# A change to a kernel

A Trainium2 kernel in raw Bass. Each change is traced through the code before it is run; then its result is given, and at the end why.

## The inputs

From the reference program:

~~~python
kernel_name = 'mk_seq_postln_d2_jaxref_r8_b3adc5'
~~~

The reference program's inputs, by name, type and shape:

~~~text
L0_attn_x: float32 [4, 1024, 128]
L0_attn_W_in: float32 [512, 128]
L0_attn_conv_w: float32 [256, 1, 4]
L0_attn_conv_b: float32 [256]
L0_attn_W_x: float32 [33, 256]
L0_attn_W_dt: float32 [256, 1]
L0_attn_b_dt: float32 [256]
L0_attn_A_log: float32 [256, 16]
L0_attn_D_param: float32 [256]
L0_attn_W_out: float32 [128, 256]
L0_ffn_gate_w: float32 [16, 128]
L0_ffn_w_gate_up: float32 [16, 128, 128]
L0_ffn_w_down: float32 [16, 64, 128]
L0_ffn_shared_w_gate: float32 [352, 128]
L0_ffn_shared_w_up: float32 [352, 128]
L0_ffn_shared_w_down: float32 [128, 352]
L0_ffn_shared_gate_w: float32 [1, 128]
L1_attn_W_ih: float32 [80, 128]
L1_attn_W_hh: float32 [80, 20]
L1_attn_b_ih: float32 [80]
L1_attn_b_hh: float32 [80]
L1_attn_W_mu: float32 [3, 20]
L1_attn_b_mu: float32 [3]
L1_attn_W_sig: float32 [1, 20]
L1_attn_b_sig: float32 [1]
L1_ffn_router_w: float32 [4, 128, 4]
L1_ffn_router_b: float32 [4, 4]
L1_ffn_ln_g: float32 [4, 4, 128]
L1_ffn_ln_b: float32 [4, 4, 128]
L1_ffn_w1: float32 [4, 4, 128, 512]
L1_ffn_b1: float32 [4, 4, 512]
L1_ffn_w2: float32 [4, 4, 512, 128]
L1_ffn_b2: float32 [4, 4, 128]
~~~

## The kernel

This version passes the check below. Parts that the changes do not touch are left out, as marked.

~~~python
from contextlib import ExitStack
import concourse.bass as bass
from concourse import mybir
F32 = mybir.dt.float32
BF16 = mybir.dt.bfloat16
ALU = mybir.AluOpType
ACT = mybir.ActivationFunctionType
P = 128
B, T, D = 4, 1024, 128
TAPS = 4
DI, S = 256, 16
NB = DI // P
HALF = 512
NH = T // HALF
CH = 128
NCH = T // CH
CT = B * CH
E0, F0, SH = 16, 64, 352
SB = -(-SH // P)
U0 = E0 * F0 // P + SB
PE_ = 20
L, E1, F1 = 4, 4, 512
FB = F1 // P
EPS = 1e-5
NEVER = -3.0e38
RING = 8
ROWS = 3
def program(nc, A, out):
    with ExitStack() as ctx:
        def sem(name):
            return ctx.enter_context(nc.semaphore(name))
        body(nc, A, ctx, sem, out)
def body(nc, A, ctx, sem, out):
    def sbuf(name, shape, dt=F32):
        return ctx.enter_context(nc.sbuf_tensor(name, shape, dt))
    def psum(name, shape, dt=F32):
        return ctx.enter_context(nc.psum_tensor(name, shape, dt))
    PAD = TAPS - 1
    NS = NB * S
# ... lines 40 to 48 left out
    w_out = sbuf("w_out", [P, NB, P])
# ... lines 50 to 55 left out
    du = sbuf("du", [P, NB, CT])
# ... lines 57 to 65 left out
    rows_dram = nc.dram_tensor("rows_dram", [2, 2, S, CT], F32, kind="Internal").ap()
    comb0_dram = nc.dram_tensor("comb0_dram", [2, E0, CT], F32, kind="Internal").ap()
    comb1_dram = nc.dram_tensor("comb1_dram", [2, E1, CT], F32, kind="Internal").ap()
    w1_dram = nc.dram_tensor("w1_dram", [L * E1, P, F1], F32, kind="Internal").ap()
    ones = sbuf("ones", [P, 1])
    scratch = sbuf("scratch", [P, 1])
    mean_w = sbuf("mean_w", [P, P])
    minus_half = sbuf("minus_half", [P, B])
    w_router0 = sbuf("w_router0", [P, E0])
    w_gate = sbuf("w_gate", [P, U0, P])
    w_up = sbuf("w_up", [P, U0, P])
    w_down = sbuf("w_down", [P, U0, P])
    w_share = sbuf("w_share", [P, 1])
# ... lines 79 to 97 left out
    w_ih = sbuf("w_ih", [P, P])
    w_hh = sbuf("w_hh", [PE_ + 2, P])
    hist = sbuf("hist", [PE_ + 2, 2, B, CH])
# ... lines 101 to 104 left out
    w_mu = sbuf("w_mu", [PE_ + 2, 4])
    w_mub = sbuf("w_mub", [PE_ + 2, 4, P])
    steps = sbuf("steps", [P, 2, 2, CH])
    icol = sbuf("icol", [P, NCH])
    causal = sbuf("causal", [P, CH], BF16)
# ... lines 110 to 130 left out
    w1 = sbuf("w1", [P, E1, F1])
    w2 = sbuf("w2", [P, E1, FB, D])
    w_router1 = sbuf("w_router1", [P, L, E1 + 1])
    mean1 = sbuf("mean1", [P, B])
    b_router1 = sbuf("b_router1", [P, L, B, E1])
    ln_g = sbuf("ln_g", [P, L * E1])
    ln_b = sbuf("ln_b", [P, L * E1])
    b1 = sbuf("b1", [P, L * E1 * FB])
    b1f = sbuf("b1f", [P, L * E1 * FB])
    b2 = sbuf("b2", [P, L * E1])
# ... lines 141 to 153 left out
    p_hid = psum("p_hid", [P, 2, CT])
    p_acc1 = psum("p_acc1", [P, CT])
    p_misc1 = psum("p_misc1", [P, CT])
# ... lines 157 to 183 left out
    mz_taken = sem("m_z_taken")
# ... lines 185 to 189 left out
    dt_taken = sem("m_dt_taken")
# ... lines 191 to 212 left out
    loaded = sem("r_loaded")
    loaded_w = sem("r_loaded_w")
    steps_loaded = [sem(f"a_steps_loaded{k}") for k in range(2)]
    raw_loaded = [sem(f"r_raw_loaded{k}") for k in range(E1)]
    folded = sem("r_folded")
    fold_scaled = sem("r_fold_scaled")
    fold_grown = sem("r_fold_grown")
    fold_mean = sem("r_fold_mean")
# ... lines 221 to 225 left out
    fold_done = sem("r_fold_done")
# ... lines 227 to 296 left out
    NL = L + 1
    UN = E1 * FB
    tile = lambda t, j: t[:, j * P:(j + 1) * P]
    flat = lambda t: t.rearrange("p b t -> p (b t)")
    def norm_pe(nm, n, src, ready, early=None):
# ... lines 302 to 323 left out
    def norm_act(nm, n, centred=None):
        yield
        nc.scalar.wait_ge(nm.centred_done, (n + 1) if centred is None else centred)
        nc.scalar.activation(nm.square[:, :], nm.centred[:, :], ACT.Square).then_inc(nm.square_done, 1)
        yield
        yield
        yield
        yield
    def norm_dve(nm, n, src, ready, dst, means=None):
# ... lines 333 to 346 left out
    def norm_pool(nm, n):
        yield
        yield
        nc.gpsimd.wait_ge(nm.var_taken, n + 1)
        nc.gpsimd.tensor_tensor(nm.rstd[:, :], nm.var[:, :], minus_half[:, :], ALU.pow).then_inc(nm.rstd_done, 1)
        yield
        yield
        yield
# ... lines 355 to 387 left out
    def choose_act(n, arg, tanh_, s_arg, s_tanh):
        nc.scalar.wait_ge(s_arg, n + 1)
        nc.scalar.activation(tanh_[:, :, :], arg[:, :, :], ACT.Tanh).then_inc(s_tanh, 1)
# ... lines 391 to 406 left out
        for _ in range(3):
# ... lines 408 to 475 left out
        for _ in range(3):
# ... lines 477 to 494 left out
        def weigh(u):
            n = q * U0 + u
            if u > 1:
                dve.wait_ge(down_done, n - 1)
            dve.wait_ge(hid_done, n + 1)
            if u < E0 // 2:
                dve.wait_ge(rows0_loaded[u % 2], 32 * (q * (E0 // 4) + u // 2 + 1))
                weight = rows0[:, u % 2, :]
            else:
                dve.wait_ge(share_ready, q + 1)
                weight = share[:, :]
            nc.vector.tensor_tensor(hid0w[:, u % 2, :], hid0[:, :], weight, ALU.mult).then_inc(hidw_done, 1)
# ... lines 507 to 530 left out
    NORM = 5
    LAYER = NORM + UN + 2
    att_slots = lambda q: 19 + q
    past = lambda q: q * (q + 1) // 2
    FOLD = 19 + 3 * U0
    def layer1_pe(q):
# ... lines 537 to 548 left out
        for _ in range(4):
# ... lines 550 to 569 left out
        for _ in range(7):
# ... lines 571 to 577 left out
        def mean_of_two(n):
            pe.wait_ge(g_summed, n * E1 - 1)
            nc.tensor.matmul(p_misc1[:, :], mean_w[:, :], part[:, :], start=True, stop=False, skip_group_check=True)
            pe.wait_ge(g_weighted, n * E1)
            nc.tensor.matmul(p_misc1[:, :], mean_w[:, :], terms[:, (E1 - 1) % 2, :], start=False, stop=True,
                             skip_group_check=True).then_inc(n1.mean_done, 1)
        for l in range(L):
            n = q * L + l
# ... lines 586 to 605 left out
            for v in range(UN + 2):
                if v < UN:
                    if v >= 2:
                        pe.wait_ge(g_gelu, n * UN + v - 1)
                    if v % FB == 0:
                        pe.wait_ge(w1_loaded[v // FB], 16 * (n + 1))
                    nc.tensor.matmul(p_hid[:, v % 2, :], w1[:, v // FB, (v % FB) * P:(v % FB + 1) * P], xhat[:, :],
                                     start=True, stop=True).then_inc(g_h, 1)
                if v == 0:
                    pe.wait_ge(g_comb, n + 1)
# ... lines 616 to 618 left out
                if v >= 2:
                    w = v - 2
                    e, f = w // FB, w % FB
                    pe.wait_ge(g_gelu, n * UN + w + 1)
                    if f == 0:
                        pe.wait_ge(w2_loaded[e], 16 * (n + 1))
# ... lines 625 to 628 left out
                    nc.tensor.matmul((p_misc1, p_acc1)[e % 2][:, :], w2[:, e, f, :], hid1[:, w % 2, :],
                                     start=(f == 0), stop=(f == FB - 1)).then_inc(g_y, 1)
                yield
        yield from norm_pe(n1, q * NL + L, xl[:, L % 2, :], (n1.src_ready, (q + 1) * NL), lambda: mean_of_two((q + 1) * L))
    def layer1_act(q):
        act = nc.scalar
        for _ in range(3):
            yield
        act.wait_ge(mup_done, q * 4 + 4)
        nc.scalar.activation(esig[:, :], p_hid[:, 1, :], ACT.Exp, scale=-1.0).then_inc(esig_done, 1)
        for _ in range(4):
            yield
        for i in range(q + 1):
# ... lines 642 to 648 left out
            act.wait_ge(q_done, past(q) + i + 1)
            nc.scalar.activation(at_w[:, i % 2, :], at_q[:, :], ACT.Exp, scale=-1.0).then_inc(w_done, 1)
            yield
        for _ in range(10):
            yield
        act.wait_ge(x3t_done, q + 1)
        nc.scalar.copy(x3[:, :], p_misc1[:, :]).then_inc(n1.src_ready, 1)
        yield
        for l in range(L):
# ... lines 658 to 670 left out
            for v in range(UN + 2):
                if v < UN:
                    act.wait_ge(g_h, n * UN + v + 1)
                    if v >= 2:
                        act.wait_ge(g_y, n * UN + v - 1)
                    nc.scalar.activation(hid1[:, v % 2, :], p_hid[:, v % 2, :], ACT.Gelu,
                                         bias=b1f[:, l * UN + v:l * UN + v + 1]).then_inc(g_gelu, 1)
                if v == 1:
                    act.wait_ge(g_combT, n + 1)
                    if n:
                        act.wait_ge(g_comb_stored, 16 * n)
                    nc.scalar.copy(combT1[:, :], p_acc1[0:E1, :]).then_inc(g_combT_taken, 1)
                if v == UN and l < L - 1 and q + 3 < NCH:
                    act.preload_act_table(ACT.Exp)
                yield
        yield from norm_act(n1, q * NL + L, q + 1)
    def layer1_dve(q):
        dve = nc.vector
        dve.wait_ge(mup_done, q * 4 + 1)
        nc.vector.tensor_scalar(mw[:, 0, :], p_hid[:, 0, :], 0.0, None, ALU.max).then_inc(mup_taken, 1)
        yield
        dve.wait_ge(mup_done, q * 4 + 2)
# ... lines 693 to 705 left out
        def mu_scan(js):
            for j in js:
                mm = nc.vector.tensor_tensor_scan(mu[:, j, 1:CH + 1], tile(mw[:, 0, :], j), tile(mdrive, j), mu[:, j, 0:1],
                                                  ALU.mult, ALU.add)
            return mm
# ... lines 711 to 717 left out
        nc.vector.tensor_tensor(at_a[:, :].rearrange("p (b t) -> p b t", b=B), mw[:, 1, :].rearrange("p (b t) -> p b t", b=B),
                                steps[:, q % 2, 1:2, :].to_broadcast([P, B, CH]), ALU.mult).then_inc(m_step, 1)
        dve.wait_ge(mu_done, q + 1)
        nc.vector.tensor_tensor(at_b[:, :].rearrange("p (b t) -> p b t", b=B), mu[:, :, 1:CH + 1],
# ... lines 722 to 740 left out
        dve.wait_ge(ss_summed, q + 1)
        nc.vector.tensor_scalar(ss[:, :], p_misc1[:, 0:B], 1e-24, None, ALU.max).then_inc(ss_done, 1)
        yield
        yield
# ... lines 745 to 770 left out
        for _ in range(3):
            yield
        for l in range(L):
# ... lines 774 to 793 left out
            dve.wait_ge(n1.rstd_rows, q * NL + l + 1)
            nc.vector.tensor_tensor(xhat[:, :], src, p_misc1[:, :], ALU.mult).then_inc(n1.out_done, 1)
            yield
            def weigh(e):
                m = n * E1 + e
                dve.wait_ge(g_y, n * UN + (e + 1) * FB)
                dve.wait_ge(g_rows_loaded[e // 2], 16 * (n + 1))
                nc.vector.scalar_tensor_tensor(out=terms[:, e % 2, :], in0=(p_misc1, p_acc1)[e % 2][:, :],
                                               scalar=b2[:, l * E1 + e:l * E1 + e + 1], in1=comb_b[:, e, :],
                                               op0=ALU.add, op1=ALU.mult).then_inc(g_weighted, 1)
            def add(e):
# ... lines 805 to 812 left out
                nc.vector.tensor_tensor(xl[:, (l + 1) % 2, :] if done else part[:, :], part[:, :] if e else first,
                                        terms[:, e % 2, :], ALU.add).then_inc(n1.src_ready if done else g_summed, 1)
                if done:
                    dve.sem_inc(g_summed, 1)
# ... lines 817 to 832 left out
        for _ in range(8):
# ... lines 834 to 860 left out
        for _ in range(5):
# ... lines 862 to 870 left out
    def layer0_pool(q):
        yield
        yield from norm_pool(n0, 2 * q)
        for _ in range(9 + 3 * U0):
            yield
        yield from norm_pool(n0, 2 * q + 1)
    def lstm_pe(i):
        pe = nc.tensor
        pe.wait_ge(h_ready, 2)
        for t in range(CH):
            if i or t:
                pe.wait_ge(h_done, i * CH + t)
            before = hist[:, i % 2, :, t - 1:t] if t else hist[:, 1 - i % 2, :, CH - 1:CH]
            nc.tensor.matmul(gate_bank(i)[:, :, t:t + 1], w_hh[:, :], before,
                             start=False, stop=False, skip_group_check=True).then_inc(gates_done, 1)
            yield
    def lstm_act(i):
        act = nc.scalar
        for t in range(CH):
            n = i * CH + t
            act.wait_ge(gates_done, n + 1)
            gates = gate_bank(i)[0:96, :, t:t + 1].rearrange("p b o -> p (b o)")
            nc.scalar.activation(gates, gates, ACT.Tanh, scale=0.5).then_inc(act_done, 1)
            nc.scalar.activation(cand[:, :], gate_bank(i)[96:128, :, t:t + 1].rearrange("p b o -> p (b o)"), ACT.Tanh)\
                .then_inc(cand_done, 1)
            act.wait_ge(cell_done, n + 1)
            nc.scalar.activation(cell_t[64:64 + PE_, :], cell[32:32 + PE_, :], ACT.Tanh, scale=0.5).then_inc(cell_tanh, 1)
            yield
    def lstm_dve(i):
        dve = nc.vector
        for t in range(CH):
# ... lines 902 to 904 left out
            nc.vector.scalar_tensor_tensor(out=gate(32), in0=gate(32), scalar=1.0,
                                           in1=cell[32:32 + PE_, :], op0=ALU.add, op1=ALU.mult).then_inc(keep_done, 1)
            dve.wait_ge(cand_done, n + 1)
            nc.vector.scalar_tensor_tensor(out=add_c[32:32 + PE_, :], in0=gate(0), scalar=1.0,
                                           in1=cand[0:PE_, :], op0=ALU.add, op1=ALU.mult).then_inc(keep_done, 1)
            dve.wait_ge(keep_done, 2 * n + 2)
            nc.vector.scalar_tensor_tensor(out=cell[32:32 + PE_, :], in0=gate(32), scalar=0.5,
                                           in1=add_c[32:32 + PE_, :], op0=ALU.mult, op1=ALU.add).then_inc(cell_done, 1)
            dve.wait_ge(cell_tanh, n + 1)
            if t == 0 and i > 1:
# ... lines 915 to 919 left out
    PRE = 10
    def mamba_pre_pe(u):
        pe = nc.tensor
        x = lambda k: xin[:, u % 2, :, k:k + CH]
        def taps(j, ks):
            for k in ks:
                mm = nc.tensor.matmul(p_hid[:, 1 - j, :].rearrange("p (b t) -> p b t", b=B), w_tap[:, j, k, :], x(k),
                                      start=(k == 0), stop=(k == TAPS - 1))
            if k == TAPS - 1:
                mm.then_inc(conv_done, 1)
        pe.wait_ge(m_prep, PREP)
        pe.wait_ge(xin_loaded[u % 2], 16 * (u // 2 + 1))
        if u > 3:
            pe.wait_ge(g_gelu, (u - 3) * L * UN)
        if u:
            pe.wait_ge(ssm_taken, u)
# ... lines 936 to 942 left out
        if u:
            pe.wait_ge(xm_done, u)
            pe.wait_ge(dt_taken, u * NB)
        taps(1, (0, 1))
        yield
        taps(1, (2, 3))
        yield
        def z(j, bank):
            nc.tensor.matmul(bank[:, :].rearrange("p (b t) -> p b t", b=B), w_in[:, DI + j * P:DI + (j + 1) * P], x(PAD),
                             start=True, stop=True).then_inc(mz_done, 1)
        if u > 3:
            pe.wait_ge(n1.out_done, (u - 3) * NL)
# ... lines 955 to 963 left out
        pe.wait_ge(ssm_taken, u + 1)
        pe.wait_ge(mz_taken, u * NB + 1)
        for j, bank in ((0, p_hid[:, 0, :]), (1, p_acc1[:, :])):
            nc.tensor.matmul(bank, w_dt[:, j * P:(j + 1) * P], ssm[:, :], start=True, stop=True).then_inc(dt_done, 1)
        yield
        yield
    def mamba_pre_act(u):
        act = nc.scalar
        yield
        yield
        act.wait_ge(conv_done, u * NB + 1)
        if u:
            act.wait_ge(y_begun, u * NB)
        nc.scalar.activation(xd[:, 0, :], p_hid[:, 1, :], ACT.Silu, bias=conv_b[:, 0:1]).then_inc(conv_taken, 1)
        yield
        yield
        yield
        act.wait_ge(conv_done, u * NB + 2)
        nc.scalar.activation(xd[:, 1, :], p_hid[:, 0, :], ACT.Silu, bias=conv_b[:, 1:2]).then_inc(conv_taken, 1)
        yield
        if u:
            act.wait_ge(gated, u * NB)
        act.wait_ge(mz_done, u * NB + 1)
        nc.scalar.activation(zs[:, 0, :], p_acc1[:, :], ACT.Silu).then_inc(mz_taken, 1)
        yield
        act.wait_ge(ssm_done, u + 1)
        if u:
            act.wait_ge(ssm_stored, 16 * u)
        nc.scalar.copy(ssm[:, :], p_hid[0:2 * S + 1, 1, :]).then_inc(ssm_taken, 1)
        yield
        act.wait_ge(mz_done, u * NB + 2)
        nc.scalar.activation(zs[:, 1, :], p_misc1[:, :], ACT.Silu).then_inc(mz_taken, 1)
        yield
        for j, bank in ((0, p_hid[:, 0, :]), (1, p_acc1[:, :])):
            act.wait_ge(dt_done, u * NB + j + 1)
            nc.scalar.activation(t_abs[:, j, :], bank, ACT.Abs, bias=b_dt[:, j:j + 1]).then_inc(dt_abs, 1)
            nc.scalar.activation(flat(delta[:, j, :, :]), bank, ACT.Relu, bias=b_dt[:, j:j + 1]).then_inc(dt_taken, 1)
            yield
    def mamba_pre_sp(u):
        for _ in range(8):
            yield
        nc.sync.wait_ge(ssm_taken, u + 1)
        nc.sync.dma_start(rows_dram[u % 2].rearrange("k s t -> (k s) t"), ssm[0:2 * S, :]).then_inc(ssm_stored, 16)
        yield
        yield
        nc.sync.wait_ge(ssm_stored, 16 * (u + 1))
        for s_ in range(ROWS):
            load_rows(u, s_)
        yield
    def load_rows(u, s_):
        n = u * S + s_
        if n >= ROWS:
            nc.sync.wait_ge(weighed_done, (n - ROWS + 1) * NB)
        nc.sync.dma_start(rows[:, n % ROWS, :, :], rows_dram[u % 2, :, s_, :].rearrange("(o k) t -> o k t", o=1).to_broadcast([P, 2, CT]))\
            .then_inc(rows_loaded[n % ROWS], 16)
    def rows_ready(eng, u, s_):
        n = u * S + s_
        eng.wait_ge(rows_loaded[n % ROWS], 16 * (n // ROWS + 1))
    SOFT = 13
    def mamba_soft_act(u):
        act = nc.scalar
        for j in range(NB):
            act.wait_ge(dt_abs, u * NB + j + 1)
            nc.scalar.activation(t_abs[:, j, :], t_abs[:, j, :], ACT.Exp, scale=-1.0).then_inc(soft_exp, 1)
            yield
        yield
# ... lines 1030 to 1034 left out
        for _ in range(6):
# ... lines 1036 to 1038 left out
        for _ in range(3):
            yield
    def mamba_soft_dve(u):
# ... lines 1042 to 1053 left out
        for j in range(NB):
# ... lines 1055 to 1057 left out
            dve.wait_ge(delta_done, u * NB + j + 1)
            nc.vector.tensor_tensor(du[:, j, :], flat(delta[:, j, :, :]), xd[:, j, :], ALU.mult).then_inc(du_done, 1)
            yield
        for _ in range(3):
# ... lines 1062 to 1064 left out
        for _ in range(5):
# ... lines 1066 to 1088 left out
    def put_drive(u, k):
# ... lines 1090 to 1094 left out
        if n >= 2:
            pool.wait_ge(scan_done, n - 1)
        nc.gpsimd.tensor_tensor(flat(drive[:, n % 2, :, :]), du[:, j, :], rows[:, (u * S + s_) % ROWS, 0, :], ALU.mult).then_inc(driven, 1)
        pool.wait_ge(driven, n + 1)
        pool.wait_ge(kc_done, u + 1)
        first = drive[:, n % 2, :, 0:1].rearrange("p b o -> p (b o)")
        nc.gpsimd.tensor_tensor(first, first, kc[:, j, s_, :], ALU.add).then_inc(drive_done, 1)
    def mamba_scan_pool(u, early):
        pool = nc.gpsimd
        for k in range(NS):
# ... lines 1105 to 1115 left out
            yield
    def mamba_scan_pe(u, early):
        pe = nc.tensor
        def sum_y(k):
            n, j = u * NS + k, k % NB
            pe.wait_ge(weighed_done, n + 1)
            nc.tensor.matmul(p_hid[:, j, :], ident[:, :], weighed[:, n % 2, :], start=False, stop=(k >= NS - NB),
                             skip_group_check=True).then_inc(y_summed, 1)
        for k in range(NS):
            n, j = u * NS + k, k % NB
            if early and k < NB:
                pe.wait_ge(y_begun, u * NB + j + 1)
                if k == 0:
                    pe.wait_ge(dt_taken, (u + 1) * NB)
                nc.tensor.matmul(p_hid[:, j, :], ident[:, :], y[:, j, :], start=True, stop=False, skip_group_check=True)
            if early and k:
# ... lines 1132 to 1134 left out
        if early:
            sum_y(NS - 1)
    def mamba_scan_act(u, early):
        act = nc.scalar
        for k in range(NS):
            n = u * NS + k
            if k:
                save_carry(u, k - 1)
            yield
            yield
    def save_carry(u, k):
        n, s_, j = u * NS + k, k // NB, k % NB
        nc.scalar.wait_ge(scan_done, n + 1)
        nc.scalar.wait_ge(kc_done, u + 1)
        nc.scalar.copy(carry[:, j, s_, :], state[:, n % 2, :, CH - 1:CH].rearrange("p b o -> p (b o)")).then_inc(carried, 1)
    def mamba_scan_dve(u, early):
        dve = nc.vector
        for k in range(NS):
# ... lines 1153 to 1169 left out
            yield
    def mamba_scan_sp(u, early):
        for k in range(NS):
            s_, j = k // NB, k % NB
            if j == 1 and s_ + ROWS - 1 < S and s_:
                load_rows(u, s_ + ROWS - 1)
            yield
            yield
    def decays(u):
        act = nc.scalar
        for k in range(NS):
            n, s_, j = u * NS + k, k // NB, k % NB
            if k < NB:
                act.wait_ge(delta_done, u * NB + j + 1)
            if n >= RING:
                act.wait_ge(scan_done, n - RING + 1)
            nc.scalar.activation(decay[:, n % RING, :, 1:CH], delta[:, j, :, 1:CH], ACT.Exp, scale=a_neg[:, j, s_:s_ + 1])\
                .then_inc(decay_done, 1)
            yield
    def mamba_leave_act(u, early):
        save_carry(u, NS - 1)
        for _ in range(3):
            yield
    def mamba_leave_dve(u, early):
        dve = nc.vector
        dve.wait_ge(y_summed, (u + 1) * NS)
        for j in range(NB):
            nc.vector.tensor_tensor(du[:, j, :], p_hid[:, j, :] if early else y[:, j, :], zs[:, j, :], ALU.mult).then_inc(gated, 1)
        yield
        yield
        dve.wait_ge(out_done, u + 1)
        if u:
            dve.wait_ge(n0.centred_done, 2 * u - 1)
        nc.vector.tensor_tensor(xm[:, :].rearrange("p (b t) -> p b t", b=B), xin[:, u % 2, :, PAD:],
                                (p_acc1[:, :] if early else p_hid[:, 0, :]).rearrange("p (b t) -> p b t", b=B),
                                ALU.add).then_inc(xm_done, 1)
        yield
    def mamba_leave_pe(u, early):
        pe = nc.tensor
        yield
        pe.wait_ge(gated, (u + 1) * NB)
        if u > 2:
            pe.wait_ge(g_gelu, (u - 2) * L * UN)
        for j in range(NB):
            mm = nc.tensor.matmul(p_acc1[:, :] if early else p_hid[:, 0, :], w_out[:, j, :], du[:, j, :],
                                  start=(j == 0), stop=(j == NB - 1))
        mm.then_inc(out_done, 1)
        yield
        yield
    def mamba_leave_sp(u, early):
        yield
        yield
        if u + 2 < NCH:
            nc.sync.wait_ge(xm_done, u + 1)
            load_x(u + 2)
        yield
    def load_x(u):
        nc.sync.dma_start(xin[:, u % 2, :, :], A["xT"][:, :, u * CH - PAD:(u + 1) * CH]).then_inc(xin_loaded[u % 2], 16)
    def fold_pe():
        pe = nc.tensor
        pe.wait_ge(loaded_w, 4 * 16)
        pe.wait_ge(ssm_taken, 3)
        for k in range(L * E1):
            yield
            pe.wait_ge(raw_loaded[k % E1], 16 * (k // E1 + 1))
            for f in range(FB):
                mm = nc.tensor.matmul(p_acc1[:, k * FB + f:k * FB + f + 1], w1[:, k % E1, f * P:(f + 1) * P], ln_b[:, k:k + 1],
                                      start=True, stop=True)
            mm.then_inc(folded, 1)
            for _ in range(2):
                yield
            pe.wait_ge(fold_grown, k + 1)
            if k:
                pe.wait_ge(fold_scaled, k)
            nc.tensor.matmul(p_misc1[:, :], mean_w[:, :], w1[:, k % E1, :], start=True, stop=True).then_inc(fold_mean, 1)
        for _ in range(12):
            yield
    def fold_dve():
        dve = nc.vector
        dve.wait_ge(loaded_w, 4 * 16)
        for k in range(L * E1):
            yield
            yield
            dve.wait_ge(folded, k + 1)
            nc.vector.tensor_scalar(w1[:, k % E1, :], w1[:, k % E1, :], ln_g[:, k:k + 1], None, ALU.mult).then_inc(fold_grown, 1)
            yield
            dve.wait_ge(fold_mean, k + 1)
            nc.vector.tensor_tensor(w1[:, k % E1, :], w1[:, k % E1, :], p_misc1[:, :], ALU.subtract).then_inc(fold_scaled, 1)
        nc.vector.tensor_tensor(b1f[:, :], b1[:, :], p_acc1[:, 0:L * UN], ALU.add).then_inc(fold_done, 1)
        for _ in range(12):
            yield
    def load_raw(k):
        nc.sync.dma_start(w1[:, k % E1, :], A["w1T"][k]).then_inc(raw_loaded[k % E1], 16)
    def fold_sp():
        sp = nc.sync
        for k in range(L * E1):
            yield
            yield
            if k:
                sp.wait_ge(fold_scaled, k)
                sp.dma_start(w1_dram[k - 1], w1[:, (k - 1) % E1, :]).then_inc(fold_stored, 16)
            yield
            if k and k + E1 - 1 < L * E1:
                sp.wait_ge(fold_stored, 16 * k)
                load_raw(k + E1 - 1)
        sp.wait_ge(fold_scaled, L * E1)
        sp.dma_start(w1_dram[L * E1 - 1], w1[:, E1 - 1, :]).then_inc(fold_stored, 16)
        sp.wait_ge(fold_stored, 16 * L * E1)
        for e in range(E1):
            load_w1(0, e)
            load_w2(0, e)
        for _ in range(12):
            yield
    def load_w1(n, e):
        nc.sync.dma_start(w1[:, e, :], w1_dram[(n % L) * E1 + e]).then_inc(w1_loaded[e], 16)
    def load_w2(n, e):
        nc.sync.dma_start(w2[:, e, :, :], A["w2T"][(n % L) * E1 + e]).then_inc(w2_loaded[e], 16)
    def load_steps(q):
        nc.sync.dma_start(steps[:, q % 2, :, :], A["c_steps"][q].rearrange("(o k) t -> o k t", o=1).to_broadcast([P, 2, CH]))\
            .then_inc(steps_loaded[q % 2], 16)
    def layer0_sp(q):
        sp = nc.sync
        for _ in range(12):
# ... lines 1293 to 1309 left out
        for _ in range(12):
            yield
    def layer1_sp(q):
        sp = nc.sync
        for _ in range(att_slots(q)):
# ... lines 1315 to 1318 left out
        for l in range(L):
            n = q * L + l
            for v in range(LAYER):
# ... lines 1322 to 1325 left out
                if w == 2:
# ... lines 1327 to 1329 left out
                    for k in range(2):
                        sp.dma_start(comb_b[:, 2 * k:2 * k + 2, :], comb1_dram[n % 2, 2 * k:2 * k + 2, :].rearrange("(o e) t -> o e t", o=1)
                                     .to_broadcast([P, 2, CT])).then_inc(g_rows_loaded[k], 16)
                e = (w - 6) // FB
                if w >= 6 and (w - 6) % FB == 0 and e < E1 and n + 1 < NCH * L:
                    sp.wait_ge(g_h, n * UN + (e + 1) * FB)
                    load_w1(n + 1, e)
                    sp.wait_ge(g_y, n * UN + (e + 1) * FB)
                    load_w2(n + 1, e)
                yield
            if n + 1 < NCH * L:
                sp.wait_ge(g_y, (n + 1) * UN)
                load_w1(n + 1, E1 - 1)
                load_w2(n + 1, E1 - 1)
        for _ in range(5):
            yield
        sp.wait_ge(n1.out_done, (q + 1) * NL)
        sp.dma_start(out[:, :, q * CH:(q + 1) * CH], result[:, :].rearrange("p (b t) -> p b t", b=B)).then_inc(stored, 16)
    def nothing(n):
        for _ in range(n):
            yield
    SCAN, LEAVE = 2 * NS, 3
    EARLY = 2
    PREP = NB * TAPS + 2
    L0_AT = 1
    BURST = {LAYER - 1: 1, 0: 1, 1: 2, 2: 2, 3: 2}
    def period(i, of, soft):
        lstm = of.get("lstm")
        lstm = lstm(i) if lstm and 0 <= i < NCH else nothing(CH if 0 <= i < NCH else 0)
        layer1 = of["layer1"](i - 1) if i >= 1 else None
        layer0 = of["layer0"](i + 1) if i + 1 < NCH and "layer0" in of else None
        fold = of["fold"]() if i == 0 and "fold" in of else None
        u = i + 2
        early = False
        get = lambda what, n, u, *a: of[what](u, *a) if what in of else nothing(n)
        scan = leave = pre = soft_next = None
        if u < NCH:
            scan, leave = get("scan", SCAN, u, early), get("leave", LEAVE, u, early)
        if u + 1 < NCH:
            pre, soft_next = get("pre", PRE, u + 1), get("soft", SOFT, u + 1)
        burst = of["decays"](u) if u < NCH and "decays" in of else nothing(NS)
        att = att_slots(i - 1) if layer1 else 0
        ends = att + L * LAYER + 5 if layer1 else 0
        done = dict(scan=0, leave=0, fold=0, pre=0, soft=0)
        fold_slots = 3 * L * E1 + 12 + 1
        slot = 0
        def advance(g, what, n):
            if done[what] <= n:
                next(g, None)
                done[what] += 1
        total = max(CH if i < NCH else 0, ends)
        tail = ends - 5
        while slot < total or (u < NCH and done["leave"] <= LEAVE) or (u + 1 < NCH and done["pre"] <= PRE) \
                or (i == 0 and done["fold"] <= fold_slots):
            next(lstm, None)
            o = (slot - att) % LAYER
            if u < NCH and layer1 and att - 1 <= slot < tail - 2:
                for _ in range(BURST.get(o, 0)):
                    next(burst, None)
            if layer1:
                next(layer1, None)
            heavy = layer1 is not None and slot >= att and NORM + 1 <= o < LAYER - 1 and slot < tail
            last = layer1 is not None and att < slot < tail and o == LAYER - 1
            if layer0 and not ((heavy or last) and slot < CH) and slot >= (L0_AT if layer1 else 0):
                next(layer0, None)
            if i == 0:
                advance(fold, "fold", fold_slots) if fold else done.__setitem__("fold", done["fold"] + 1)
            if u + 1 < NCH and done["pre"] > PRE:
                advance(soft_next, "soft", SOFT)
            if u < NCH:
                if soft[1] <= SOFT:
                    next(soft[0], None)
                    soft[1] += 1
                elif layer1 is None:
                    if done["scan"] == 0:
                        for _ in range(6):
                            next(burst, None)
                    elif done["scan"] % 2 == 0:
                        next(burst, None)
                    if done["scan"] <= SCAN:
                        advance(scan, "scan", SCAN)
                elif heavy:
                    advance(scan, "scan", SCAN)
                if slot >= tail and (done["scan"] > SCAN or (layer1 and done["scan"] >= SCAN)) and done["leave"] <= LEAVE:
                    if done["scan"] == SCAN:
                        next(scan, None)
                        done["scan"] += 1
                    advance(leave, "leave", LEAVE)
            if u + 1 < NCH and (slot >= tail if i else done["leave"] > LEAVE - 1 and done["fold"] > fold_slots):
                advance(pre, "pre", PRE)
            slot += 1
        for g in (layer1, layer0):
            for _ in g or ():
                pass
        return [soft_next, done["soft"]]
    def opening(of):
        get = lambda what, u, n, *a: of[what](u, *a) if what in of else nothing(n)
        def unit(u):
            burst = of["decays"](u) if "decays" in of else nothing(NS)
            yield from get("soft", u, SOFT)
            scan = get("scan", u, SCAN, True)
            for k in range(SCAN):
                if k == 0:
                    for _ in range(6):
                        next(burst, None)
                elif k % 2 == 0:
                    next(burst, None)
                next(scan)
                yield
            next(scan, None)
            yield from get("leave", u, LEAVE, True)
            yield from get("pre", u + 1, PRE)
        for _ in get("pre", 0, PRE):
            pass
        for _ in unit(0):
            pass
        second = unit(1)
        layer0 = of["layer0"](0) if "layer0" in of else nothing(0)
        live = [second, layer0]
        while live:
            live = [g for g in live if next(g, live) is not live]
    def whole(of):
        opening(of)
        if "start" in of:
            of["start"]()
        soft = [of["soft"](2) if "soft" in of else nothing(SOFT), 0]
        for i in range(NCH + 1):
            soft = period(i, of, soft)
    with nc.Block() as block:
        @block.sync
        def _(sp):
            for dst, name in ((w_in[:, :], "w_inT"), (conv_b[:, :], "conv_bT"), (w_x[:, :, :], "w_xT"), (w_dt[2 * S:2 * S + 1, :], "w_dtT"),
                              (b_dt[:, :], "b_dtT"), (a_neg[:, :, :], "a_logT"), (d_par[:, :], "d_parT"), (ident[:, :], "c_ident"),
                              (w_out[:, :, :], "w_outT")):
                sp.dma_start(dst, A[name]).then_inc(m_loaded, 16)
            sp.dma_start(y[:, :, :].rearrange("p j t -> p (j t)"),
                         A["conv_wT"].rearrange("(o j) k c -> o (j k c)", o=1).to_broadcast([P, NB * TAPS * P])).then_inc(m_loaded, 16)
            sp.dma_start(xin[:, 0, :, PAD:], A["xT"][:, :, 0:CH]).then_inc(xin_loaded[0], 16)
            load_x(1)
            for dst, name in ((w_router0[:, :], "w_router0T"), (w_share[:, :], "w_shareT"),
                              (w_gate[:, :, :], "w_gateT"), (w_up[:, :, :], "w_upT"), (w_down[:, :, :], "w_downT"),
                              (w_ih[:, :], "w_ihT"), (w_hh[:, :], "w_hhT"), (hist[PE_:PE_ + 2, :, :, :], "c_ones"),
                              (w_mu[:, :], "w_muT"), (icol[:, :], "c_icol"), (causal[:, :], "c_causal")):
                sp.dma_start(dst, A[name]).then_inc(loaded, 16)
            for dst, name in ((ln_g[:, :], "ln_gT"), (ln_b[:, :], "ln_bT"), (b1[:, :], "b1T"), (b2[:, :], "b2T")):
                sp.dma_start(dst, A[name]).then_inc(loaded_w, 16)
            sp.wait_ge(loaded_w, 4 * 16)
            sp.dma_start(w_router1[:, :, 0:E1], A["w_router1T"].rearrange("p (l e) -> p l e", l=L)).then_inc(loaded_w, 16)
            for j in range(B):
                sp.dma_start(b_router1[:, :, j, :], A["b_router1T"].rearrange("(o l) e -> o l e", o=1).to_broadcast([P, L, E1]))\
                    .then_inc(loaded_w, 16)
            load_steps(0)
            load_steps(1)
            for k in range(E1):
                load_raw(k)
            whole(dict(pre=mamba_pre_sp, scan=mamba_scan_sp, leave=mamba_leave_sp, fold=fold_sp, layer0=layer0_sp, layer1=layer1_sp))
            sp.wait_ge(stored, NCH * 16)
        @block.gpsimd
        def _(pool):
            nc.gpsimd.memset(mean_w[:, :], 1.0 / D).then_inc(prep_p, 1)
            nc.gpsimd.memset(ones[:, :], 1.0).then_inc(prep_p, 1)
            nc.gpsimd.memset(w_router1[:, :, E1:E1 + 1], 1.0 / D).then_inc(prep_p, 1)
            nc.gpsimd.memset(minus_half[:, :], -0.5).then_inc(prep_p, 1)
            nc.gpsimd.memset(logit0[:, :, E0:], -NEVER).then_inc(prep_p, 1)
            nc.gpsimd.memset(logit1[:, :, 4:8], NEVER).then_inc(prep_p, 1)
            nc.gpsimd.memset(logit1[:, :, 8:16], -NEVER).then_inc(prep_p, 1)
            nc.gpsimd.memset(cell[:, :], 0.0).then_inc(prep_p, 1)
            nc.gpsimd.memset(hist[0:PE_, 1, :, CH - 1:CH], 0.0).then_inc(h_ready, 1)
            nc.gpsimd.memset(mu[:, :, CH:CH + 1], 0.0).then_inc(prep_p, 1)
            nc.gpsimd.memset(xin[:, 0, :, 0:PAD], 0.0).then_inc(prep_p, 1)
            nc.gpsimd.memset(w_dt[0:2 * S, :], 0.0).then_inc(prep_p, 1)
            nc.gpsimd.memset(decay[:, :, :, 0:1], 0.0).then_inc(prep_p, 1)
            nc.gpsimd.memset(carry[:, :, :, :], 0.0).then_inc(prep_p, 1)
            pool.wait_ge(prep_p, 13)
            pool.wait_ge(m_prep, PREP)
            whole(dict(soft=mamba_soft_pool, scan=mamba_scan_pool, layer0=layer0_pool, layer1=layer1_pool))
        @block.tensor
        def _(pe):
            pe.wait_ge(prep_p, 13)
            def start():
                pe.wait_ge(loaded, 11 * 16)
                pe.wait_ge(loaded_w, 9 * 16)
                pe.wait_ge(prep_v, 4)
            of = dict(pre=mamba_pre_pe, scan=mamba_scan_pe, leave=mamba_leave_pe, fold=fold_pe, layer0=layer0_pe, layer1=layer1_pe, lstm=lstm_pe)
            whole(dict(of, start=start))
        @block.scalar
        def _(act):
            act.wait_ge(prep_p, 13)
            act.wait_ge(m_loaded, 10 * 16)
            nc.scalar.activation(a_neg[:, :, :], a_neg[:, :, :], ACT.Exp).then_inc(m_prep, 1)
            whole(dict(pre=mamba_pre_act, soft=mamba_soft_act, scan=mamba_scan_act, leave=mamba_leave_act, decays=decays,
                       layer0=layer0_act, layer1=layer1_act, lstm=lstm_act))
        @block.vector
        def _(dve):
            dve.wait_ge(prep_p, 13)
            dve.wait_ge(m_loaded, 10 * 16)
            for j in range(NB):
                for k in range(TAPS):
                    at = (j * TAPS + k) * P
                    nc.vector.tensor_tensor(w_tap[:, j, k, :], w_in[:, j * P:(j + 1) * P], y[:, at // CT, at % CT:at % CT + P],
                                            ALU.mult).then_inc(m_prep, 1)
            dve.wait_ge(m_prep, 1 + NB * TAPS)
            nc.vector.tensor_scalar(a_neg[:, :, :], a_neg[:, :, :], -1.0, None, ALU.mult).then_inc(m_prep, 1)
            def start():
                dve.wait_ge(loaded, 11 * 16)
                dve.wait_ge(loaded_w, 9 * 16)
                nc.vector.tensor_scalar(w_hh[0:PE_, :], w_hh[0:PE_, :], 0.5, None, ALU.mult).then_inc(prep_v, 1)
                nc.vector.tensor_scalar(w_mu[0:PE_, :], w_mu[0:PE_, :], 0.5, None, ALU.mult).then_inc(prep_v, 1)
                dve.wait_ge(prep_v, 2)
                nc.vector.tensor_scalar(w_mu[:, 1:2], w_mu[:, 1:2], 1.0 / T, None, ALU.mult).then_inc(prep_v, 1)
                dve.wait_ge(prep_v, 3)
                nc.vector.tensor_copy(w_mub[:, :, :], w_mu[:, :].rearrange("p (n o) -> p n o", o=1).to_broadcast([PE_ + 2, 4, P]))\
                    .then_inc(prep_v, 1)
                dve.sem_inc(h_ready, 1)
            of = dict(soft=mamba_soft_dve, scan=mamba_scan_dve, leave=mamba_leave_dve, fold=fold_dve, layer0=layer0_dve,
                      layer1=layer1_dve, lstm=lstm_dve)
            whole(dict(of, start=start))
def kernel(**a):
# ... lines 1548 to 1570 left out
    w_ih, w_hh = a["L1_attn_W_ih"], a["L1_attn_W_hh"]
    b_ih, b_hh = a["L1_attn_b_ih"], a["L1_attn_b_hh"]
    wide_ih, wide_hh = np.zeros((D, P), np.float32), np.zeros((PE_ + 2, P), np.float32)
    for at, g in ((0, 0), (32, 1), (64, 3), (96, 2)):
# ... lines 1575 to 1579 left out
    w_mu = np.concatenate([np.concatenate([a["L1_attn_W_mu"], a["L1_attn_W_sig"]]).T,
                           np.concatenate([a["L1_attn_b_mu"], a["L1_attn_b_sig"]])[None],
                           np.zeros((1, 4), np.float32)])
# ... lines 1583 to 1607 left out
    A, ins = {}, {}
    for name, v in arrays.items():
        v = np.ascontiguousarray(v)
        ins["in_" + name] = v
        A[name] = nc.dram_tensor("in_" + name, v.shape, _mybir.dt.from_np(v.dtype), kind="ExternalInput").ap()
    out = nc.dram_tensor("out_xT", (P, B, T), F32, kind="ExternalOutput").ap()
# ... lines 1614 to 1617 left out
~~~

## The check

Each version is built for the chip and then run in the instruction-level simulator with its race detector on. The run must end, and the outputs must be finite and agree with the reference within bounds. A version can fail by a data race, a semaphore race, a deadlock, NaN or inf, wrong values, a read of memory that it has not written, or a refusal by the build. The simulator fills memory that was never written with NaN and refuses most reads of bytes that still belong to an earlier tile.

## Change 1, to the kernel above

~~~diff
--- before.py
+++ after.py
@@ -1186,6 +1186,7 @@
             nc.scalar.activation(decay[:, n % RING, :, 1:CH], delta[:, j, :, 1:CH], ACT.Exp, scale=a_neg[:, j, s_:s_ + 1])\
                 .then_inc(decay_done, 1)
             yield
+    out_bank = lambda u, early: (p_misc1 if u == 2 else p_acc1)[:, :] if early else p_hid[:, 0, :]
     def mamba_leave_act(u, early):
         save_carry(u, NS - 1)
         for _ in range(3):
@@ -1201,17 +1202,19 @@
         if u:
             dve.wait_ge(n0.centred_done, 2 * u - 1)
         nc.vector.tensor_tensor(xm[:, :].rearrange("p (b t) -> p b t", b=B), xin[:, u % 2, :, PAD:],
-                                (p_acc1[:, :] if early else p_hid[:, 0, :]).rearrange("p (b t) -> p b t", b=B),
+                                out_bank(u, early).rearrange("p (b t) -> p b t", b=B),
                                 ALU.add).then_inc(xm_done, 1)
         yield
     def mamba_leave_pe(u, early):
         pe = nc.tensor
         yield
         pe.wait_ge(gated, (u + 1) * NB)
+        if early:
+            pe.wait_ge(mz_taken, (u + 1) * NB)
         if u > 2:
             pe.wait_ge(g_gelu, (u - 2) * L * UN)
         for j in range(NB):
-            mm = nc.tensor.matmul(p_acc1[:, :] if early else p_hid[:, 0, :], w_out[:, j, :], du[:, j, :],
+            mm = nc.tensor.matmul(out_bank(u, early), w_out[:, j, :], du[:, j, :],
                                   start=(j == 0), stop=(j == NB - 1))
         mm.then_inc(out_done, 1)
         yield
@@ -1223,6 +1226,29 @@
             nc.sync.wait_ge(xm_done, u + 1)
             load_x(u + 2)
         yield
+    def bulk_sp():
+        sp = nc.sync
+        for dst, name in ((w_router0[:, :], "w_router0T"), (w_share[:, :], "w_shareT"),
+                          (w_gate[:, :, :], "w_gateT"), (w_up[:, :, :], "w_upT"), (w_down[:, :, :], "w_downT"),
+                          (w_ih[:, :], "w_ihT"), (w_hh[:, :], "w_hhT"), (hist[PE_:PE_ + 2, :, :, :], "c_ones"),
+                          (w_mu[:, :], "w_muT"), (icol[:, :], "c_icol"), (causal[:, :], "c_causal")):
+            sp.dma_start(dst, A[name]).then_inc(loaded, 16)
+            yield
+        for dst, name in ((ln_g[:, :], "ln_gT"), (ln_b[:, :], "ln_bT"), (b1[:, :], "b1T"), (b2[:, :], "b2T")):
+            sp.dma_start(dst, A[name]).then_inc(loaded_w, 16)
+            yield
+        sp.wait_ge(loaded_w, 4 * 16)
+        sp.dma_start(w_router1[:, :, 0:E1], A["w_router1T"].rearrange("p (l e) -> p l e", l=L)).then_inc(loaded_w, 16)
+        for j in range(B):
+            sp.dma_start(b_router1[:, :, j, :], A["b_router1T"].rearrange("(o l) e -> o l e", o=1).to_broadcast([P, L, E1]))\
+                .then_inc(loaded_w, 16)
+            yield
+        load_steps(0)
+        yield
+        load_steps(1)
+        for k in range(E1):
+            yield
+            load_raw(k)
     def load_x(u):
         nc.sync.dma_start(xin[:, u % 2, :, :], A["xT"][:, :, u * CH - PAD:(u + 1) * CH]).then_inc(xin_loaded[u % 2], 16)
     def fold_pe():
@@ -1250,12 +1276,21 @@
         for k in range(L * E1):
             yield
             yield
-            dve.wait_ge(folded, k + 1)
-            nc.vector.tensor_scalar(w1[:, k % E1, :], w1[:, k % E1, :], ln_g[:, k:k + 1], None, ALU.mult).then_inc(fold_grown, 1)
             yield
             dve.wait_ge(fold_mean, k + 1)
             nc.vector.tensor_tensor(w1[:, k % E1, :], w1[:, k % E1, :], p_misc1[:, :], ALU.subtract).then_inc(fold_scaled, 1)
         nc.vector.tensor_tensor(b1f[:, :], b1[:, :], p_acc1[:, 0:L * UN], ALU.add).then_inc(fold_done, 1)
+        for _ in range(12):
+            yield
+    def fold_act():
+        act = nc.scalar
+        act.wait_ge(loaded_w, 4 * 16)
+        for k in range(L * E1):
+            yield
+            yield
+            act.wait_ge(folded, k + 1)
+            nc.scalar.activation(w1[:, k % E1, :], w1[:, k % E1, :], ACT.Copy, scale=ln_g[:, k:k + 1]).then_inc(fold_grown, 1)
+            yield
         for _ in range(12):
             yield
     def load_raw(k):
@@ -1349,10 +1384,33 @@
         for _ in range(n):
             yield
     SCAN, LEAVE = 2 * NS, 3
-    EARLY = 2
+    EARLY = 3
     PREP = NB * TAPS + 2
     L0_AT = 1
     BURST = {LAYER - 1: 1, 0: 1, 1: 2, 2: 2, 3: 2}
+    def fill_pe(bank, columns):
+        for at in range(0, columns, CT):
+            n = min(CT, columns - at)
+            nc.tensor.matmul(bank[:, 0:n], mean_w[:, :], w_gate[:, 0:FB, :].rearrange("p u c -> p (u c)")[:, 0:n],
+                             start=True, stop=True)
+    L0_WIDE = {1, 5, 7, 46, 48, 52, 54} | set(range(11, 44))
+    FILL = (704, 384, 0)
+    def filling(i, slot, o, wide, done, last):
+        if i == 0 and done["leave"] == 0:
+            wide += done["scan"] % 2
+            return p_misc1, FILL[wide]
+        if done["pre"] >= 10 or (last and i and slot >= att_slots(i - 1) + L * LAYER + 5):
+            return p_hid[:, 1, :], FILL[wide]
+        if i == 0:
+            return None, 0
+        q = i - 1
+        att, tail = att_slots(q), att_slots(q) + L * LAYER
+        if slot < att:
+            wide += slot < 4 or 8 <= slot < 8 + q or slot == 9 + q
+            return p_acc1 if slot < 8 else p_hid[:, 1, :], FILL[wide]
+        if slot < tail and 0 <= o <= 3:
+            return p_hid[:, 1, :], CT >> wide
+        return None, 0
     def period(i, of, soft):
         lstm = of.get("lstm")
         lstm = lstm(i) if lstm and 0 <= i < NCH else nothing(CH if 0 <= i < NCH else 0)
@@ -1360,7 +1418,7 @@
         layer0 = of["layer0"](i + 1) if i + 1 < NCH and "layer0" in of else None
         fold = of["fold"]() if i == 0 and "fold" in of else None
         u = i + 2
-        early = False
+        early = i == 0
         get = lambda what, n, u, *a: of[what](u, *a) if what in of else nothing(n)
         scan = leave = pre = soft_next = None
         if u < NCH:
@@ -1373,6 +1431,7 @@
         done = dict(scan=0, leave=0, fold=0, pre=0, soft=0)
         fold_slots = 3 * L * E1 + 12 + 1
         slot = 0
+        fill, k0 = of.get("fill"), 0
         def advance(g, what, n):
             if done[what] <= n:
                 next(g, None)
@@ -1390,8 +1449,11 @@
                 next(layer1, None)
             heavy = layer1 is not None and slot >= att and NORM + 1 <= o < LAYER - 1 and slot < tail
             last = layer1 is not None and att < slot < tail and o == LAYER - 1
+            wide = 0
             if layer0 and not ((heavy or last) and slot < CH) and slot >= (L0_AT if layer1 else 0):
                 next(layer0, None)
+                wide = int(k0 in L0_WIDE)
+                k0 += 1
             if i == 0:
                 advance(fold, "fold", fold_slots) if fold else done.__setitem__("fold", done["fold"] + 1)
             if u + 1 < NCH and done["pre"] > PRE:
@@ -1417,6 +1479,10 @@
                     advance(leave, "leave", LEAVE)
             if u + 1 < NCH and (slot >= tail if i else done["leave"] > LEAVE - 1 and done["fold"] > fold_slots):
                 advance(pre, "pre", PRE)
+            if fill and slot < CH and i < NCH:
+                bank, columns = filling(i, slot, o, wide, done, u + 1 >= NCH)
+                if columns:
+                    fill(bank, columns)
             slot += 1
         for g in (layer1, layer0):
             for _ in g or ():
@@ -1428,6 +1494,7 @@
             burst = of["decays"](u) if "decays" in of else nothing(NS)
             yield from get("soft", u, SOFT)
             scan = get("scan", u, SCAN, True)
+            bulk = of["bulk"]() if u == 0 and "bulk" in of else nothing(0)
             for k in range(SCAN):
                 if k == 0:
                     for _ in range(6):
@@ -1435,8 +1502,12 @@
                 elif k % 2 == 0:
                     next(burst, None)
                 next(scan)
+                if k >= 4 and k % 2 == 0:
+                    next(bulk, None)
                 yield
             next(scan, None)
+            for _ in bulk:
+                pass
             yield from get("leave", u, LEAVE, True)
             yield from get("pre", u + 1, PRE)
         for _ in get("pre", 0, PRE):
@@ -1466,23 +1537,7 @@
                          A["conv_wT"].rearrange("(o j) k c -> o (j k c)", o=1).to_broadcast([P, NB * TAPS * P])).then_inc(m_loaded, 16)
             sp.dma_start(xin[:, 0, :, PAD:], A["xT"][:, :, 0:CH]).then_inc(xin_loaded[0], 16)
             load_x(1)
-            for dst, name in ((w_router0[:, :], "w_router0T"), (w_share[:, :], "w_shareT"),
-                              (w_gate[:, :, :], "w_gateT"), (w_up[:, :, :], "w_upT"), (w_down[:, :, :], "w_downT"),
-                              (w_ih[:, :], "w_ihT"), (w_hh[:, :], "w_hhT"), (hist[PE_:PE_ + 2, :, :, :], "c_ones"),
-                              (w_mu[:, :], "w_muT"), (icol[:, :], "c_icol"), (causal[:, :], "c_causal")):
-                sp.dma_start(dst, A[name]).then_inc(loaded, 16)
-            for dst, name in ((ln_g[:, :], "ln_gT"), (ln_b[:, :], "ln_bT"), (b1[:, :], "b1T"), (b2[:, :], "b2T")):
-                sp.dma_start(dst, A[name]).then_inc(loaded_w, 16)
-            sp.wait_ge(loaded_w, 4 * 16)
-            sp.dma_start(w_router1[:, :, 0:E1], A["w_router1T"].rearrange("p (l e) -> p l e", l=L)).then_inc(loaded_w, 16)
-            for j in range(B):
-                sp.dma_start(b_router1[:, :, j, :], A["b_router1T"].rearrange("(o l) e -> o l e", o=1).to_broadcast([P, L, E1]))\
-                    .then_inc(loaded_w, 16)
-            load_steps(0)
-            load_steps(1)
-            for k in range(E1):
-                load_raw(k)
-            whole(dict(pre=mamba_pre_sp, scan=mamba_scan_sp, leave=mamba_leave_sp, fold=fold_sp, layer0=layer0_sp, layer1=layer1_sp))
+            whole(dict(pre=mamba_pre_sp, bulk=bulk_sp, scan=mamba_scan_sp, leave=mamba_leave_sp, fold=fold_sp, layer0=layer0_sp, layer1=layer1_sp))
             sp.wait_ge(stored, NCH * 16)
         @block.gpsimd
         def _(pool):
@@ -1507,17 +1562,19 @@
         def _(pe):
             pe.wait_ge(prep_p, 13)
             def start():
+                pe.wait_ge(mz_taken, 3 * NB)
                 pe.wait_ge(loaded, 11 * 16)
                 pe.wait_ge(loaded_w, 9 * 16)
                 pe.wait_ge(prep_v, 4)
-            of = dict(pre=mamba_pre_pe, scan=mamba_scan_pe, leave=mamba_leave_pe, fold=fold_pe, layer0=layer0_pe, layer1=layer1_pe, lstm=lstm_pe)
+            of = dict(pre=mamba_pre_pe, scan=mamba_scan_pe, leave=mamba_leave_pe, fold=fold_pe, layer0=layer0_pe, layer1=layer1_pe, lstm=lstm_pe,
+                      fill=fill_pe)
             whole(dict(of, start=start))
         @block.scalar
         def _(act):
             act.wait_ge(prep_p, 13)
             act.wait_ge(m_loaded, 10 * 16)
             nc.scalar.activation(a_neg[:, :, :], a_neg[:, :, :], ACT.Exp).then_inc(m_prep, 1)
-            whole(dict(pre=mamba_pre_act, soft=mamba_soft_act, scan=mamba_scan_act, leave=mamba_leave_act, decays=decays,
+            whole(dict(pre=mamba_pre_act, soft=mamba_soft_act, scan=mamba_scan_act, leave=mamba_leave_act, decays=decays, fold=fold_act,
                        layer0=layer0_act, layer1=layer1_act, lstm=lstm_act))
         @block.vector
         def _(dve):
~~~

### Trace

1. Diff by hunk.
 - `out_bank`: for early units, u=2 uses p_misc1 and u=0,1 use p_acc1; otherwise p_hid[:,0].
 - `mamba_leave_dve` and `mamba_leave_pe` use it, and PE gains a wait on `mz_taken`.
 - `bulk_sp` takes over the weight, `loaded`, `loaded_w`, steps and raw w1 DMAs.
 - `fold_dve` loses the ln_g multiply, and `fold_act` gains it (`folded`, `fold_grown`).
 - EARLY goes from 2 to 3. `fill_pe`, `L0_WIDE`, `FILL` and `filling` are new; the fills write p_misc1, p_hid[:,1] or p_acc1.
 - `early = i == 0` in `period`; `k0`, `wide` and the fill call are added.
 - `opening` steps `bulk` in unit 0.
 - The block bodies: SP gets `bulk`; PE `start` waits for `mz_taken` 6 and PE gets `fill`; ACT gets `fold_act`.

2. Does the moved bulk load still deliver all bytes and counts? The list is 11 DMAs on `loaded` (176), then 4 on `loaded_w` (64), a wait for 64, then 1+4 more (144), the two steps and four raw loads. These equal `11 * 16` and `9 * 16` in `start`. The generator yields 11+4+4+1+4 = 24 times. `k >= 4 and k % 2 == 0` over 64 slots gives 30 calls, so it runs out, and `for _ in bulk: pass` drains any rest. SP passes through unit 0 before anything in `period`. `loaded_w` at 64 still means the first four have landed, because SP waits for 64 before issuing the fifth. The layer 0 readers in `opening` are partly left out; nothing printed shows a read ahead of its wait.

3. Does `fold_act` line up with PE and DVE? PE slots in period 0: slot 0 waits and yields, slot 1 does the four column matmuls and `folded`=1, slot 2 is idle, slot 3 waits `fold_grown` 1 and issues the mean matmul. ACT: slots 0 and 1 yield, slot 2 waits `folded` 1 and scales. DVE: three yields, then in slot 3 waits `fold_mean` 1 and subtracts. Each wait is on an earlier or same-slot producer and no cycle appears. For k=4, w1[:,0] is reloaded, PE waits `raw_loaded[0]` 32 and ACT follows PE's `folded` 5, so ACT's access is ordered after the DMA. The ACT Copy reads SBUF with a [P,1] scale, which is a legal ACTIVATE form. For the last, k=15, PE's mean falls in slot 48. All three keep three slots per k.

4. Do the early leave and the added waits hang? For u=0,1,2 `mz_taken` must reach 2, 4, 6. `pre(u)` on ACT adds two per unit and precedes scan(u). In `start`, 6 is supplied by pre(0), pre(1), pre(2), all in `opening`. For u=2 the out matmul goes to p_misc1. DVE reads the same `out_bank`. These are matched.

5. Are the fill's operands valid? `w_gate[:, 0:FB, :]` flattened is 512 columns, mean_w is memset and covered by `prep_p`, and PE has waited `loaded` 176 in `start` before any `period`. 704 splits into 512 and 192, each within one 2 KiB bank. Legal.

6. Which bank does the fill hit in period 0? `filling` returns `p_misc1, FILL[wide]` when `i == 0 and done["leave"] == 0`. With i=0, layer1 is None, so ends=0 and tail=-5. Leave advances only after done["scan"] > 64, and scan starts only after the soft slots. So done["leave"] is 0 for at least the first 65 slots, which contain all 48 fold slots.

7. Who else owns p_misc1 then? `fold_pe` writes it: `nc.tensor.matmul(p_misc1[:, :], mean_w[:, :], w1[:, k % E1, :], start=True, stop=True).then_inc(fold_mean, 1)`. DVE reads it: `w1[:, k % E1, :], p_misc1[:, :], ALU.subtract).then_inc(fold_scaled, 1)`. The next mean matmul is guarded by `if k: pe.wait_ge(fold_scaled, k)`, so the code itself treats DVE's read as needing a wait before PE writes again. Does the fill have such a wait? `fill_pe` contains only matmuls with no wait.

8. Could `wide` suppress the fill at the critical slot? Slot 3, k=0: layer0 takes a step each slot from slot 0, so k0 is 3, and 3 is not in L0_WIDE. done["scan"] is 0 because soft starts at 0 of 13 in period 0. Thus wide=0 and 704 columns are written. Within the slot the PE order is lstm, layer0, fold (mean matmul), then scan and pre, then fill. Soft on PE is `nothing`, scan has not begun and pre has not begun, so the fill follows the mean matmul directly. A middle trip, k=5, is slot 18: k0=18 is wide, done["scan"]%2 decides between 384 and 0. Where it is 384, the fill happens. The next slots 4 and 5 also fill before PE's next `fold_scaled` wait at slot 6: 4 is not wide (704), 5 is wide (384).

9. Is there some indirect order? DVE's subtract for k=0 starts only after `fold_mean` 1, which the mean matmul raises. The fill is the very next PE instruction on the same bank, with nothing that waits on DVE. PE matmuls run in order, so the fill begins while DVE is about to read all 512 columns. The Trainium skill's PSUM page says a TensorE write and a VectorE read on the same bank and quadrant at the same time raise a collision, and nothing arbitrates. Besides the conflict, the mean would be replaced by the mean of w_gate columns, so values would be wrong too. The suspicion is not closed by any line.

10. Other fill banks: in period 0 the fills use p_hid[:,1] once done["pre"] is 10, and from period 1 they use p_acc1 below slot 8 and p_hid[:,1] later. Their neighbours are largely in left-out lines of layer1, so no finding is drawn.

11. Weighing. Loads, waits, fold hand-off and early leave appear consistent. The fill into p_misc1 in slot 3 of period 0 is unordered with DVE's fold read on every schedule. The race is met before any output comparison could show wrong values. The forecast is a data race on the p_misc1 bank between PE's fill and the VectorE subtract.

Verdict before the run: it fails with a data race (chance of passing: 4 in 100).

### Result

The version failed with a data race.

~~~text
PsumBankConflict: PSUM bank conflict (core 0): DVE READ(p_misc1) and the earlier PE WRITE(p_misc1) both use PSUM bank 5, partitions 0-31, and nothing orders them: the earlier instruction is PE instruction #207 and engine DVE is only synchronized with PE instructions through #198.
Prior Instruction I-4180 :  PE Matmult out=[dt.float32@p_misc1_set:[[512, 128], [1, 192]]] in=[dt.float32@w_gate_set:[[1408, 128], [1, 192]], dt.float32@mean_w_set:[[128, 128], [1, 128]]] start_tensor_calc=True stop_tensor_calc=True tile_size=(128, 128) tile_position=(0, 0) 
Current Instruction I-21250 : DVE TensorTensor wait:S[r_fold_mean]>=1 out=[dt.float32@w1_set:[[2048, 128], [1, 512]]] in=[dt.float32@w1_set:[[2048, 128], [1, 512]], dt.float32@p_misc1_set:[[512, 128], [1, 512]]] op=AluOpType.subtract  update:S[r_fold_scaled]++1
~~~

## Trying a fix

Steps 6 to 9 found it: the 192-column PE #207 is a fill's tail, beyond #198, which `fold_mean` 1 covers. A repair must keep fills off bank 5 between each mean matmul and its subtract, so slots 3k+3 and 3k+4 are skipped and `fold_scaled` is awaited before the rest.

~~~diff
--- before.py
+++ after.py
@@ -1263,11 +1263,13 @@
                                       start=True, stop=True)
             mm.then_inc(folded, 1)
-            for _ in range(2):
-                yield
-            pe.wait_ge(fold_grown, k + 1)
+            yield
             if k:
                 pe.wait_ge(fold_scaled, k)
+            yield
+            pe.wait_ge(fold_grown, k + 1)
             nc.tensor.matmul(p_misc1[:, :], mean_w[:, :], w1[:, k % E1, :], start=True, stop=True).then_inc(fold_mean, 1)
-        for _ in range(12):
+        for t in range(12):
+            if t == 2:
+                pe.wait_ge(fold_scaled, L * E1)
             yield
     def fold_dve():
@@ -1397,4 +1399,6 @@
     FILL = (704, 384, 0)
     def filling(i, slot, o, wide, done, last):
+        if i == 0 and 3 <= slot < 3 * L * E1 + 2 and slot % 3 != 2:
+            return None, 0
         if i == 0 and done["leave"] == 0:
             wide += done["scan"] % 2
~~~

Mean matmuls stay in slots 3 to 48. Fills now occur in slots 0 to 2, in every third slot from 5, and in all from 50, each after the wait for the previous subtract; the next mean matmul follows them in PE order. The yields keep their number, and each wait comes two slots after its subtract, so a deadlock is unlikely. The larger risk is a second conflict at the later fills into `p_acc1` or `p_hid`, whose neighbours are partly left out. Chance of passing: 66 in 100.

The patched version passed the check.

The run confirms that the reported conflict is gone and that neither the moved wait nor the later fills fail in the simulator; no chip ran it. The patch cures the fault: fills in slots 3k+3 and 3k+4 are left out, an overlap given up. The forecast's "in every third slot from 5, and in all from 50" is false: `FILL` already gives 0 in slots 14, 20, 26, 32, 38, 52 and 54, and from slot 78, where `done["leave"]` is above 0, period 0 has no more fills of `p_misc1`.

## Why change 1 failed

The rule is the Trainium skill's, on its PSUM page: two engines must not use one bank and quadrant at once, and the accesses must be guarded by semaphore. The base kernel had no fills, and its wait on `fold_scaled` before the next mean matmul guarded the bank.

A chip would be harmed: the page says colliding reads return wrong data, and the fill also overwrites the mean.

The trace in hindsight. Steps 7 to 9 decided it: same bank, DVE reader, no wait in `fill_pe`.

Step 8 left open whether slot 18 fills ("Where it is 384, the fill happens"). Soft takes slots 0 to 13, so `done["scan"]` is 5 there, `wide` is 2 and `FILL` gives 0: no fill in that slot. Slot 19 does fill (`done["scan"]` is 6, so 384 columns) before the wait at slot 21, so the k=5 trip is exposed there. Slots 3 and 4 are enough for the finding. Slot 5, which step 8 also lists, does come before the `fold_scaled` wait of slot 6, but is probably ordered through `h_done`, which the trace did not weigh; the line that raises it is left out.

The result settles the doubt of step 9. Steps 2 and 10 rested on left-out lines, in layer 0's readers and layer 1's neighbours; the patched version runs the same later fills without a report, which settles them for the simulator only.

To carry over. When filler matmuls are added to keep TensorE busy, list for each slot which other engines read or write the bank and quadrants they write, and find what orders each such access before the fill or after it. A wait on the bank's next real writer does not cover the filler issued before it.
